# A change to a kernel

A Trainium2 kernel in Tile for eight cores. Each change is traced through the code before it is run; then its result is given, and at the end why.

## The inputs

From the reference program:

~~~python
kernel_name = 'mk_adj_resnorm_d2_adj_128_c4e846'
def setup_float32(seed: int = 0):
    np.random.seed(seed)
    _w = jnp.asarray
    def _rec_inputs():
        import jax
        import jax.numpy as jnp
        _gk = jax.random.key(0)
        x = -0.0003929 + 0.9999 * jax.random.normal(jax.random.fold_in(_gk, 1), (16, 1024, 128), jnp.float32)
        _a = jax.random.bernoulli(jax.random.fold_in(_gk, 2), 0.015625, (1024, 1024))
        _a = jnp.logical_or(_a, jnp.swapaxes(_a, -1, -2))
        _a = jnp.logical_or(_a, jnp.eye(1024, dtype=bool))
        _af = _a.astype(jnp.float32)
        _af = _af * jax.random.uniform(jax.random.fold_in(_gk, 3), (1024, 1024), jnp.float32, 0.05, 0.00012207)
        adj = _af
        return x, adj
    x, adj = _rec_inputs()
    def _L0_gnn_setup():
        import jax, jax.numpy as jnp
        import numpy as np
        key = jax.random.key(0)
        k1, k2, k3, k4 = jax.random.split(key, 4)
        B, N, F_in, F_out = (16, 8192, 128, 128)
        x = jax.random.normal(k1, (B, N, F_in), dtype=jnp.float32)
        adj = jax.random.uniform(k2, (N, N), dtype=jnp.float32) / N
        stdv = 1.0 / np.sqrt(F_in)
        weight = jax.random.uniform(k3, (F_in, F_out), dtype=jnp.float32, minval=-stdv, maxval=stdv)
        bias = jax.random.uniform(k4, (F_out,), dtype=jnp.float32, minval=-stdv, maxval=stdv)
        return {'x': x, 'adj': adj, 'weight': weight, 'bias': bias}
    _L0_gnn_all = _L0_gnn_setup()
    _L0_gnn_in = {k: v for k, v in _L0_gnn_all.items() if k in ('weight', 'bias', )}
    del _L0_gnn_all
    def _L1_gnn_setup():
        import jax, jax.numpy as jnp
        import numpy as np
        B, N, D = (32, 1024, 128)
        TIME_STEP = 5
        key = jax.random.key(0)
        ks = jax.random.split(key, 12)
        s2 = 1.0 / np.sqrt(2 * D)
        s1 = 1.0 / np.sqrt(D)
        return {'input': jax.random.normal(ks[0], (B, N, D), jnp.float32), 'in_matrix': jax.random.uniform(ks[1], (N, N), jnp.float32), 'out_matrix': jax.random.uniform(ks[2], (N, N), jnp.float32), 'w3_w': jax.random.normal(ks[3], (D, 2 * D), jnp.float32) * s2, 'w3_b': jnp.zeros((D,), jnp.float32), 'u3_w': jax.random.normal(ks[4], (D, D), jnp.float32) * s1, 'u3_b': jnp.zeros((D,), jnp.float32), 'w4_w': jax.random.normal(ks[5], (D, 2 * D), jnp.float32) * s2, 'w4_b': jnp.zeros((D,), jnp.float32), 'w5_w': jax.random.normal(ks[6], (D, 2 * D), jnp.float32) * s2, 'w5_b': jnp.zeros((D,), jnp.float32), 'u5_w': jax.random.normal(ks[7], (D, D), jnp.float32) * s1, 'u5_b': jnp.zeros((D,), jnp.float32), 'time_step': TIME_STEP}
    _L1_gnn_all = _L1_gnn_setup()
    _L1_gnn_in = {k: v for k, v in _L1_gnn_all.items() if k in ('w3_w', 'w3_b', 'u3_w', 'u3_b', 'w4_w', 'w4_b', 'w5_w', 'w5_b', 'u5_w', 'u5_b', )}
    del _L1_gnn_all
    return {
        "x": x,
        "adj": adj,
        "L0_gnn_weight": _L0_gnn_in["weight"],
        "L0_gnn_bias": _L0_gnn_in["bias"],
        "L1_gnn_w3_w": _L1_gnn_in["w3_w"],
        "L1_gnn_w3_b": _L1_gnn_in["w3_b"],
        "L1_gnn_u3_w": _L1_gnn_in["u3_w"],
        "L1_gnn_u3_b": _L1_gnn_in["u3_b"],
        "L1_gnn_w4_w": _L1_gnn_in["w4_w"],
        "L1_gnn_w4_b": _L1_gnn_in["w4_b"],
        "L1_gnn_w5_w": _L1_gnn_in["w5_w"],
        "L1_gnn_w5_b": _L1_gnn_in["w5_b"],
        "L1_gnn_u5_w": _L1_gnn_in["u5_w"],
        "L1_gnn_u5_b": _L1_gnn_in["u5_b"],
    }
def setup_inputs():
    return {k: jnp.asarray(v).astype(jnp.bfloat16) for k, v in setup_float32(0).items()}
~~~

## The kernel

This version passes the check below.

~~~python
import concourse.bass as bass
from concourse import mybir
from concourse.kernels.custom_comms.operand import get_peer_info
from concourse.libnrt import PhysicalAddress, logical_to_physical_core_id
from concourse.masks import make_identity
BF16 = mybir.dt.bfloat16
F32 = mybir.dt.float32
ACTF = mybir.ActivationFunctionType
ALU = mybir.AluOpType
ET = mybir.EngineType
N = 1024
D = 128
KB = 8
STEPS = 5
EPS = 1e-5
def rank_address(arm, rank):
    logical = arm.logical - arm.logical % 8 + rank
    return PhysicalAddress.from_phys(logical_to_physical_core_id(logical, arm.node_id_4), node_id=arm.node_id_4)
def input_shard_spec():
    return {"x": (("core_a", "core_b", "hbm"), None, None)}
def kernel(tc, ins, outs):
    nc = tc.nc
    out = outs[0]
    x = ins["x"]
    with (
        tc.sbuf_pool(name="const", bufs=1) as const,
        tc.sbuf_pool(name="work", bufs=2) as work,
        tc.sbuf_pool(name="state", bufs=1) as state,
        tc.psum_pool(name="pbig", bufs=3) as pbig,
        tc.psum_pool(name="prz", bufs=2) as prz,
        tc.psum_pool(name="phv", bufs=2) as phv,
        tc.psum_pool(name="ptr", bufs=1) as ptr,
    ):
        adjT = [const.tile([128, KB, 512], BF16, name=f"adjT{j}") for j in range(2)]
        xs = [const.tile([128, KB, D], BF16, name=f"x{b}") for b in range(2)]
        def load_adj(i):
            nc.sync.dma_start_transpose(out=adjT[i // 2][:, :, (i % 2) * 256 : (i % 2 + 1) * 256], in_=ins["adj"][i * 256 : (i + 1) * 256, :])
        w0 = const.tile([128, D], BF16, name="w0")
        brow = const.tile([1, D], BF16, name="brow")
        wsb = {}
        for k in ("w3_w", "w4_w", "w5_w", "u3_w", "u5_w"):
            wsb[k] = const.tile([128, 256 if k[0] == "w" else 128], BF16, name=k)
        load_adj(0)
        nc.sync.dma_start(out=xs[0][:], in_=x[0].rearrange("(k p) d -> p k d", p=128))
        load_adj(1)
        nc.scalar.dma_start(out=w0[:], in_=ins["L0_gnn_weight"][:, :])
        nc.scalar.dma_start(out=brow[:], in_=ins["L0_gnn_bias"].rearrange("(o d) -> o d", o=1))
        nc.sync.dma_start(out=xs[1][:], in_=x[1].rearrange("(k p) d -> p k d", p=128))
        load_adj(2)
        load_adj(3)
        for k in ("w3_w", "w4_w", "w5_w", "u3_w", "u5_w"):
            nc.sync.dma_start(out=wsb[k][:], in_=ins["L1_gnn_" + k][:, :])
        bcol = {}
        for k in ("w3_b", "w4_b", "w5_b", "u3_b", "u5_b"):
            t = const.tile([128, 1], BF16, name=k)
            nc.sync.dma_start(out=t[:], in_=ins["L1_gnn_" + k].rearrange("(p o) -> p o", o=1))
            bcol[k] = t
        ident = const.tile([128, 128], BF16, name="ident")
        make_identity(nc, ident[:])
        nident = const.tile([128, 128], BF16, name="nident")
        nc.vector.tensor_scalar(nident[:], ident[:], -1.0, None, op0=ALU.mult)
        ones = const.tile([1, 128], BF16, name="ones")
        nc.vector.memset(ones[:], 1.0)
        brow4 = const.tile([1, 4, D], BF16, name="brow4")
        for i in range(4):
            nc.vector.tensor_copy(brow4[:, i, :], brow[:])
        eps = const.tile([128, 1], F32, name="eps")
        nc.vector.memset(eps[:], EPS)
        neghalf = const.tile([128, 8], F32, name="neghalf")
        nc.vector.memset(neghalf[:], -0.5)
        center = const.tile([128, 128], BF16, name="center")
        nc.vector.tensor_scalar(center[:], ident[:], 1.0 / D, None, op0=ALU.subtract)
        bz = const.tile([128, 1], F32, name="bz")
        nc.gpsimd.tensor_add(bz[:], bcol["w3_b"][:], bcol["u3_b"][:])
        br = const.tile([128, 1], F32, name="br")
        nc.gpsimd.tensor_add(br[:], bcol["w4_b"][:], bcol["u3_b"][:])
        bh = const.tile([128, 1], F32, name="bh")
        nc.gpsimd.tensor_add(bh[:], bcol["w5_b"][:], bcol["u5_b"][:])
        wT = const.tile([128, 5, 128], BF16, name="wT")
        W4T, WDT, W5T, U3T, U5T = [wT[:, i, :] for i in range(5)]
        hN0 = [state.tile([128, KB, D], BF16, name=f"hN0_{b}") for b in range(2)]
        hN = [[state.tile([128, KB, D], BF16, name=f"hN_{b}_{i}") for i in range(2)] for b in range(2)]
        hT0 = [[state.tile([128, 512], BF16, name=f"hT0_{b}_{j}") for j in range(2)] for b in range(2)]
        curN = [hN0[0], hN0[1]]
        curT = [[hT0[b][j] for j in range(2)] for b in range(2)]
        def mm_adj(ps, src, j, ks):
            for k in ks:
                nc.tensor.matmul(ps[:], lhsT=src[:, k, :], rhs=adjT[j][:, k, :], start=(k == 0), stop=(k == KB - 1))
        wz = const.tile([128, 512], BF16, name="wz")
        nc.vector.memset(wz[:], 0.0)
        def warm(n):
            pw = phv.tile([128, 512], F32, name="hv")
            for _ in range(n):
                nc.tensor.matmul(pw[:], lhsT=wz[:, :128], rhs=wz[:], start=True, stop=True)
        mT = [[None, None], [None, None]]
        padj = [[None, None], [None, None]]
        def adj_part(b, j, half, ks=None):
            ks = ks or range(4 * half, 4 * half + 4)
            if ks[0] == 0:
                padj[b][j] = pbig.tile([128, 512], F32, name="big")
            mm_adj(padj[b][j], curN[b], j, ks)
            if ks[-1] == KB - 1:
                mT[b][j] = work.tile([128, 512], BF16, name=f"mT{j}")
                nc.scalar.activation(mT[b][j][:], padj[b][j][:], ACTF.Copy)
        G = {}
        def g1(b, j, lo=0, w=512):
            prz_t = prz.tile([128, 512], F32, name="rz")
            sl = slice(lo, lo + w)
            nc.tensor.matmul(prz_t[:, :w], lhsT=U3T, rhs=curT[b][j][:, sl], start=True, stop=False)
            nc.tensor.matmul(prz_t[:, :w], lhsT=W4T, rhs=mT[b][j][:, sl], start=False, stop=True)
            r = work.tile([128, 512], BF16, name=f"r{j}")
            nc.scalar.activation(r[:, :w], prz_t[:, :w], ACTF.Sigmoid, bias=br[:])
            G[b, j, lo] = dict(rz=prz_t, r=r)
        def g2(b, j, lo=0, w=512):
            g = G[b, j, lo]
            sl = slice(lo, lo + w)
            nc.tensor.matmul(g["rz"][:, :w], lhsT=WDT, rhs=mT[b][j][:, sl], start=False, stop=True, skip_group_check=True)
            z = work.tile([128, 512], BF16, name=f"z{j}")
            rh = work.tile([128, 512], BF16, name=f"rh{j}")
            nc.vector.tensor_mul(rh[:, :w], g["r"][:, :w], curT[b][j][:, sl])
            nc.scalar.activation(z[:, :w], g["rz"][:, :w], ACTF.Sigmoid, bias=bz[:])
            hv = phv.tile([128, 512], F32, name="hv")
            nc.tensor.matmul(hv[:, :w], lhsT=W5T, rhs=mT[b][j][:, sl], start=True, stop=False)
            g.update(z=z, rh=rh, hv=hv)
        def g3(b, j, lo=0, w=512):
            g = G[b, j, lo]
            sl = slice(lo, lo + w)
            nc.tensor.matmul(g["hv"][:, :w], lhsT=U5T, rhs=g["rh"][:, :w], start=False, stop=True)
            hvs = work.tile([128, 512], BF16, name=f"hvs{j}")
            nc.scalar.activation(hvs[:, :w], g["hv"][:, :w], ACTF.Tanh, bias=bh[:])
            d = work.tile([128, 512], BF16, name=f"d{j}")
            nc.vector.tensor_sub(d[:, :w], hvs[:, :w], curT[b][j][:, sl])
            nc.vector.tensor_mul(d[:, :w], g["z"][:, :w], d[:, :w])
            hn = work.tile([128, 512], BF16, name=f"hT_{b}_{j}")
            nc.vector.tensor_add(hn[:, :w], curT[b][j][:, sl], d[:, :w])
            g["hn"] = hn
        def g4(b, j, t):
            nc.sync.dma_start_transpose(out=hN[b][t % 2][:, 4 * j : 4 * j + 4, :], in_=G[b, j, 0]["hn"][:])
            curT[b][j] = G[b, j, 0]["hn"]
            curN[b] = hN[b][t % 2]
        everys = [state.tile([128, 8, 256], BF16, name=f"every{c}") for c in range(8)]
        E = {}
        POOLS = dict(big=pbig, rz=prz, hv=phv, tr=ptr)
        def bank(key, shape=(128, 512)):
            E[key] = POOLS[BANKS[key]].tile(list(shape), F32, name=BANKS[key])
            return E[key]
        def first(p, b, q, what, eng):
            cols = slice(256 * q, 256 * q + 256)
            half = slice(256 * (q % 2), 256 * (q % 2) + 256)
            if what == "s1":
                py = bank(p + "py")
                for k in range(KB):
                    nc.tensor.matmul(py[:, :256], lhsT=xs[b][:, k, :], rhs=adjT[q // 2][:, k, half], start=(k == 0), stop=(k == KB - 1))
            elif what == "yc":
                E[p + "yT"] = state.tile([128, 256], BF16, name=p + "yT")
                if eng == "A":
                    nc.scalar.activation(E[p + "yT"][:], E[p + "py"][:, :256], ACTF.Copy)
                else:
                    nc.vector.tensor_copy(E[p + "yT"][:], E[p + "py"][:, :256])
            elif what == "sa":
                ps = bank(p + "ps", (128, 4, 128))
                nc.tensor.matmul(ps[:, :2, :], lhsT=ident[:], rhs=xs[b][:, 2 * q : 2 * q + 2, :], start=True, stop=False)
            elif what == "sb":
                ps = E[p + "ps"]
                for i in range(2):
                    nc.tensor.matmul(ps[:, i, :], lhsT=E[p + "yT"][:, i * 128 : (i + 1) * 128], rhs=w0[:], start=False, stop=False, skip_group_check=True)
                nc.tensor.matmul(ps[:, :2, :], lhsT=ones[:], rhs=brow4[:, :2, :], start=False, stop=True)
            elif what == "bn":
                E[p + "st"] = state.tile([128, 2, 6], F32, name=p + "st")
                for i in range(2):
                    nc.vector.bn_stats(E[p + "st"][:, i, :], E[p + "ps"][:, i, :])
            elif what == "ag":
                E[p + "ag"] = state.tile([128, 2, 2], F32, name=p + "ag")
                E[p + "rs"] = state.tile([128, 2], F32, name=p + "rs")
                for i in range(2):
                    nc.vector.bn_aggr(E[p + "ag"][:, i, :], E[p + "st"][:, i, :])
            elif what == "sq":
                if eng == "A":
                    nc.scalar.activation(E[p + "rs"][:], E[p + "ag"][:, :, 1], ACTF.Sqrt, bias=eps[:])
                else:
                    nc.gpsimd.tensor_scalar(E[p + "rs"][:], E[p + "ag"][:, :, 1], EPS, None, op0=ALU.add)
                    nc.gpsimd.tensor_tensor(E[p + "rs"][:], E[p + "rs"][:], neghalf[:, :2], op=ALU.pow)
            elif what == "rc":
                nc.vector.reciprocal(E[p + "rs"][:], E[p + "rs"][:])
            elif what == "nb":
                E[p + "nb"] = state.tile([128, 2], F32, name=p + "nb")
                nc.vector.scalar_tensor_tensor(E[p + "nb"][:], E[p + "ag"][:, :, 0], -1.0, E[p + "rs"][:], op0=ALU.mult, op1=ALU.mult)
            elif what in ("n0", "n1"):
                i = int(what[1])
                dst, src = hN0[b][:, 2 * q + i, :], E[p + "ps"][:, i, :]
                scale, bias = E[p + "rs"][:, i : i + 1], E[p + "nb"][:, i : i + 1]
                if eng == "A":
                    nc.scalar.activation(dst, src, ACTF.Identity, bias=bias, scale=scale)
                else:
                    nc.vector.tensor_scalar(dst, src, scale, bias, op0=ALU.mult, op1=ALU.add)
            elif what == "tp":
                E[p + "tr"] = ptr.tile([128, 4, 128], BF16, name="tr")
                for i in range(2):
                    nc.tensor.transpose(E[p + "tr"][:, i, :], hN0[b][:, 2 * q + i, :], ident[:])
            elif what == "tc":
                dst, src = hT0[b][q // 2][:, half], E[p + "tr"][:, :2, :].rearrange("p k d -> p (k d)")
                if eng == "A":
                    nc.scalar.activation(dst, src, ACTF.Copy)
                else:
                    nc.vector.tensor_copy(dst, src)
        def weights(what, eng):
            groups = {
                "1": [
                    [("w4_w", 0, ident), ("w4_w", 1, ident)],
                    [("w3_w", 0, ident), ("w3_w", 1, ident), ("w4_w", 0, nident), ("w4_w", 1, nident)],
                    [("w5_w", 0, ident), ("w5_w", 1, ident)],
                ],
                "2": [[("u3_w", 0, ident)], [("u5_w", 0, ident)]],
            }[what[1]]
            n = len(groups)
            if what[0] == "p":
                pw = bank("pw" + what[1], (128, 4, 128))
                for g, terms in enumerate(groups):
                    for i, (name, h, rhs) in enumerate(terms):
                        nc.tensor.matmul(pw[:, g, :], lhsT=wsb[name][:, 128 * h : 128 * h + 128], rhs=rhs[:], start=(i == 0), stop=(i == len(terms) - 1))
            else:
                dst, src = wT[:, (0 if what[1] == "1" else 3) :, :][:, :n, :], E["pw" + what[1]][:, :n, :]
                if eng == "A":
                    nc.scalar.activation(dst, src, ACTF.Copy)
                else:
                    nc.vector.tensor_copy(dst, src)
        def tail_adj(p, b, j, lo, w, t, parts, i):
            if i == 0:
                E[p + "pb"] = pbig.tile([128, 512], F32, name="big")
            src = hN0[b] if t < 0 else hN[b][t % 2]
            for k in range(KB // parts * i, KB // parts * (i + 1)):
                nc.tensor.matmul(E[p + "pb"][:, :w], lhsT=src[:, k, :], rhs=adjT[j][:, k, lo : lo + w], start=(k == 0), stop=(k == KB - 1))
        def tail_copy(p, b, j, lo, w, eng):
            if w == 512 or (b, j, w) not in E:
                E[(b, j, w)] = mT[b][j] = work.tile([128, 512], BF16, name=f"mT{j}")
            dst, src = mT[b][j][:, lo : lo + w], E[p + "pb"][:, :w]
            if eng == "A":
                nc.scalar.activation(dst, src, ACTF.Copy)
            else:
                nc.vector.tensor_copy(dst, src)
        def tail_gate(p, b, j, lo, w, what, t):
            last = t == STEPS - 1
            sl = slice(lo, lo + w)
            def sb(n):
                return state.tile([128, w], BF16, name=p + n) if last else work.tile([128, 512], BF16, name=f"{n}{j}")
            if what in ("g1", "w5") and p + "h" not in E:
                E[p + "h"], E[p + "m"] = curT[b][j], mT[b][j]
            if what == "g1":
                E[p + "rz"] = prz.tile([128, 512], F32, name="rz")
            h, m = E[p + "h"][:, sl], E[p + "m"][:, sl]
            if what == "g1":
                nc.tensor.matmul(E[p + "rz"][:, :w], lhsT=U3T, rhs=h, start=True, stop=False)
                nc.tensor.matmul(E[p + "rz"][:, :w], lhsT=W4T, rhs=m, start=False, stop=True)
            elif what == "ra":
                E[p + "r"] = sb("r")
                nc.scalar.activation(E[p + "r"][:], E[p + "rz"][:, :w], ACTF.Sigmoid, bias=br[:])
            elif what == "wd":
                nc.tensor.matmul(E[p + "rz"][:, :w], lhsT=WDT, rhs=m, start=False, stop=True, skip_group_check=True)
            elif what == "za":
                E[p + "z"] = sb("z")
                nc.scalar.activation(E[p + "z"][:], E[p + "rz"][:, :w], ACTF.Sigmoid, bias=bz[:])
            elif what == "rh":
                E[p + "rh"] = sb("rh")
                nc.vector.tensor_mul(E[p + "rh"][:], E[p + "r"][:], h)
            elif what == "w5":
                E[p + "hv"] = phv.tile([128, 512], F32, name="hv")
                nc.tensor.matmul(E[p + "hv"][:, :w], lhsT=W5T, rhs=m, start=True, stop=False)
            elif what == "u5":
                nc.tensor.matmul(E[p + "hv"][:, :w], lhsT=U5T, rhs=E[p + "rh"][:], start=False, stop=True)
            elif what == "ta":
                E[p + "hvs"] = sb("hvs")
                nc.scalar.activation(E[p + "hvs"][:], E[p + "hv"][:, :w], ACTF.Tanh, bias=bh[:])
            elif what == "ds":
                E[p + "d"] = sb("d")
                nc.vector.tensor_sub(E[p + "d"][:], E[p + "hvs"][:], h)
            elif what == "dm":
                nc.vector.tensor_mul(E[p + "d"][:], E[p + "z"][:], E[p + "d"][:])
            elif what == "da":
                hn = work.tile([128, 512], BF16, name=f"hT_{b}_{j}")
                nc.vector.tensor_add(hn[:], h, E[p + "d"][:])
                curT[b][j] = hn
        def tail_turn(p, b, j, t, what):
            if what == "tp":
                E[p + "tr"] = ptr.tile([128, 4, 128], BF16, name="tr")
                for i in range(4):
                    nc.tensor.transpose(E[p + "tr"][:, i, :], curT[b][j][:, i * 128 : (i + 1) * 128], ident[:])
            else:
                nc.vector.tensor_copy(hN[b][t % 2][:, 4 * j : 4 * j + 4, :], E[p + "tr"][:])
        def tail_norm(c, g, b, j, lo, off, what):
            p = f"N{c}_"
            every = everys[c]
            src = every[:, 0, :]
            if what == "mm":
                pool = dict(big=pbig, rz=prz, hv=phv, tr=ptr)[NORM_POOLS[c]]
                ps = E[p + "ps"] = pool.tile([128, 4, 128], F32, name=NORM_POOLS[c])
                terms = [(curT[b][j], lo), (hT0[b][j], lo), (E[g + "d"], off)]
                for i in range(2):
                    for n, (t, o) in enumerate(terms):
                        nc.tensor.matmul(ps[:, i, :], lhsT=t[:, o + i : o + 256 : 2], rhs=center[:], start=(n == 0), stop=(n == 2))
                E[p + "ag"] = state.tile([128, 2, 2], F32, name=p + "ag")
                E[p + "rs"] = state.tile([128, 2], F32, name=p + "rs")
                return
            ps, ag, rs = E[p + "ps"], E[p + "ag"], E[p + "rs"]
            if what == "sq":
                sq = work.tile([128, 128], BF16, name="sq")
                nc.scalar.activation(sq[:], ps[:, 0, :], ACTF.Square, scale=D**-0.5, accum_out=ag[:, 0, 1:2])
            elif what == "bn":
                E[p + "st"] = state.tile([128, 6], F32, name=p + "st")
                nc.vector.bn_stats(E[p + "st"][:], ps[:, 1, :])
            elif what == "ag":
                nc.vector.bn_aggr(ag[:, 1, :], E[p + "st"][:])
            elif what == "pa":
                if c < POOL_NORMS:
                    nc.gpsimd.tensor_scalar(rs[:], ag[:, :, 1], EPS, None, op0=ALU.add)
                else:
                    nc.scalar.activation(rs[:], ag[:, :, 1], ACTF.Sqrt, bias=eps[:])
            elif what == "pw":
                if c < POOL_NORMS:
                    nc.gpsimd.tensor_tensor(rs[:], rs[:], neghalf[:, :2], op=ALU.pow)
                else:
                    nc.vector.reciprocal(rs[:], rs[:])
            elif what == "nm":
                nc.vector.tensor_mul(src.rearrange("p (k d) -> p k d", d=D), ps[:, :2, :], rs[:].unsqueeze(2).broadcast_to([128, 2, 128]))
            elif what == "sd":
                rows = slice(512 * j + lo, 512 * j + lo + 256)
                for arm in tc.SwitchCoreId([ET.Pool, ET.SP]):
                    r = arm.logical % 8
                    root = rank_address(arm, 0)
                    if r != 0:
                        to = get_peer_info(arm.pa, root)
                        tcc.remote_dma(every[:, r, :], src, remote_sem=tcc.sems[c], pid=to.peer_pid, routing_id=to.peer_routing_id, dma_engine_mask=to.peer_dma_mask)
                    else:
                        total = sum(get_peer_info(rank_address(arm, q), root).peer_dma_mask.bit_count() for q in range(1, 8))
                        tcc.wait_entry_barrier(synchronizes=[])
                        tcc.wait_inc(tcc.sems[c], total, acquire=[every[:, 1:, :]])
                        o = out.rearrange("(r b) n d -> b r n d", b=2)[b, :, rows, :]
                        nc.sync.dma_start(out=o.rearrange("r (p k) d -> p r (k d)", p=128), in_=every[:])
        GATES = {
            "A0": (0, 0, 0, 512, 3), "A1": (0, 1, 0, 512, 3), "B0": (1, 0, 0, 512, 3), "B1": (1, 1, 0, 512, 3),
            "LA0": (0, 0, 0, 512, 4), "LA1": (0, 1, 0, 512, 4), "LB0": (1, 0, 0, 512, 4),
            "LB10": (1, 1, 0, 256, 4), "LB11": (1, 1, 256, 256, 4),
        }
        for b, n in enumerate("AB"):
            for j in range(2):
                GATES[f"h{n}{j}"] = (b, j, 0, 512, 0)
        PRODUCTS = {
            "Bj0": (1, 0, 0, 512, 2, 2), "Bj1": (1, 1, 0, 512, 2, 2), "Aj0": (0, 0, 0, 512, 3, 2), "Aj1": (0, 1, 0, 512, 3, 2),
            "LBj0": (1, 0, 0, 512, 3, 2), "LBj10": (1, 1, 0, 256, 3, 2), "LBj11": (1, 1, 256, 256, 3, 2),
            "hAj0": (0, 0, 0, 512, -1, 4), "hAj1": (0, 1, 0, 512, -1, 4), "hBj0": (1, 0, 0, 512, -1, 4), "hBj1": (1, 1, 0, 512, -1, 4),
            "gAj0": (0, 0, 0, 512, 0, 2), "gAj1": (0, 1, 0, 512, 0, 2),
        }
        NORMS = [
            ("LA0_", 0, 0, 0, 0), ("LA0_", 0, 0, 256, 256), ("LA1_", 0, 1, 0, 0), ("LA1_", 0, 1, 256, 256),
            ("LB0_", 1, 0, 0, 0), ("LB0_", 1, 0, 256, 256), ("LB10_", 1, 1, 0, 0), ("LB11_", 1, 1, 256, 0),
        ]
        NORM_POOLS = ["tr", "big", "tr", "big", "hv", "big", "big", "big"]
        POOL_NORMS = 6
        def tail_op(name, eng, pend):
            p, what = name.rsplit("_", 1) if "_" in name else ("", name)
            if what == "tbl":
                nc.scalar.activation(scr[:], eps[:], ACTF.Sigmoid if pend is None else ACTF.Sqrt)
            elif not p:
                weights(what, eng)
            elif p[0] == "s":
                first(p + "_", int(p[1]), int(p[2]), what, eng)
            elif p == "B1p":
                tail_turn(p, pend[0], pend[1], pend[2], what)
            elif p[0] == "N":
                tail_norm(int(p[1:]), *NORMS[int(p[1:])], what)
            elif p in PRODUCTS:
                b, j, lo, w, t, parts = PRODUCTS[p]
                if what == "mc":
                    tail_copy(p + "_", b, j, lo, w, eng)
                else:
                    tail_adj(p + "_", b, j, lo, w, t, parts, int(what[1]))
            elif what in ("tp", "tc"):
                b, j, lo, w, t = GATES[p]
                tail_turn(p + "_", b, j, t, what)
            else:
                b, j, lo, w, t = GATES[p]
                tail_gate(p + "_", b, j, lo, w, what, t)
        BANKS = {
            "s00_py": "rz", "s00_ps": "hv", "s01_py": "hv", "s01_ps": "rz", "s02_py": "big", "s02_ps": "rz", "s03_py": "big", "s03_ps": "rz",
            "s10_py": "big", "s10_ps": "big", "s11_py": "big", "s11_ps": "rz", "s12_py": "big", "s12_ps": "hv", "s13_py": "hv", "s13_ps": "rz", "pw1":
            "hv", "pw2": "rz",
        }
        HEAD = """
            s00_s1:P s01_sa:P s00_sa:P s00_yc:A s00_sb:P s02_sa:P s01_s1:P s00_bn:V s00_ag:V s00_sq:A s00_rc:V s01_yc:A s11_s1:P s00_nb:V s00_n0:V
            s01_sb:P s11_yc:A s10_s1:P s01_bn:V s01_ag:V s01_sq:A s12_s1:P s01_rc:V s01_nb:V s01_n0:A s02_s1:P s12_yc:A s01_n1:A s10_yc:A s01_tp:P
            s03_sa:P s02_yc:A s03_s1:P s01_tc:A s02_sb:P s03_yc:A s10_sa:P s10_sb:P s02_bn:V s00_n1:A s03_sb:P s13_s1:P s02_ag:V s03_bn:V s02_sq:A
            s02_rc:V s03_ag:V s02_nb:V s10_bn:V s03_sq:A s00_tp:P s12_sa:P s13_yc:A s12_sb:P s10_ag:V s02_n1:A hAj0_a0:P s03_rc:V s03_nb:V s00_tc:A
            s03_n1:V hAj0_a1:P s02_n0:A s12_bn:V s10_sq:A hAj0_a2:P s03_n0:V s10_rc:V p2:P s03_tp:P s10_nb:V hAj1_a0:P c2:A s10_n0:V s12_ag:V s10_n1:A
            s11_sa:P s11_sb:P s12_sq:G s03_tc:A hBj0_a0:P s11_bn:V s10_tp:P hAj0_a3:P s11_ag:V s12_nb:V s11_sq:A s12_n0:V p1:P tbl:A s10_tc:V s11_rc:V
            s02_tp:P s11_nb:V s13_sa:P s13_sb:P hAj1_a1:P s13_bn:V hAj0_mc:A hAj1_a2:P s13_ag:V s02_tc:A c1:V s13_sq:G hAj1_a3:P s12_n1:A s11_n0:A
            hA0_w5:P s11_n1:A s12_tp:P hBj1_a0:P s13_nb:V s12_tc:V s13_n1:V hA0_g1:P hAj1_mc:V hBj0_a1:P hA0_ra:A hBj0_a2:P hA0_rh:V s11_tp:P hA1_w5:P
            s11_tc:V hA0_u5:P s13_n0:V hA0_wd:P hA0_ta:A hBj1_a1:P hA0_za:A hBj1_a2:P hA0_ds:V hBj1_a3:P hA0_dm:V s13_tp:P hA1_g1:P hBj1_mc:V
            hBj0_a3:P s13_tc:V hA1_ra:A hA0_da:V hB1_g1:P hBj0_mc:A hA1_rh:V hA1_wd:P hB1_w5:P hA1_za:A hA1_u5:P hA0_tp:P hA1_ta:A hB0_g1:P hA0_tc:V
            gAj1_a0:P hA1_ds:V hB0_ra:A hA1_dm:V hB1_ra:A hA1_da:V gAj0_a0:P hB1_rh:V hB0_rh:V hA1_tp:P hB1_u5:P hA1_tc:V hB0_w5:P hB1_ta:A hB0_u5:P
            hB0_wd:P hB0_ta:A gAj0_a1:P hB1_ds:V hB0_za:A hB0_ds:V gAj1_a1:P gAj0_mc:A hB0_dm:V hB0_da:V hB1_wd:P gAj1_mc:V hB0_tp:P hB1_za:A hB0_tc:V
            hB1_dm:V hB1_da:V
        """.split()
        TAIL = """
            A0_g1:P A0_w5:P A0_ra:A A1_g1:P A1_w5:P A0_rh:V A1_ra:A A0_wd:P A0_u5:P A0_za:A Bj0_a0:P A1_rh:V A0_ta:A A1_u5:P A0_ds:V B1p_tp:P A1_ta:A
            A1_wd:P A0_dm:V Bj1_a0:P B1p_tc:V A1_za:A A1_ds:V A1_dm:V Bj0_a1:P A0_da:V A1_da:V A0_tp:P Bj0_mc:A Bj1_a1:P A0_tc:V Aj0_a0:P Bj1_mc:V
            A1_tp:P B0_g1:P A1_tc:V B1_g1:P B0_ra:A Aj0_a1:P B1_ra:A B0_rh:V B1_rh:V B0_w5:P Aj0_mc:A B0_u5:P B0_wd:P B0_ta:A Aj1_a0:P B0_za:A B0_ds:V
            B1_w5:P B0_dm:V LA0_g1:P B0_da:V B1_u5:P LA0_ra:A B1_wd:P Aj1_a1:P B1_ta:A LA0_rh:V B1_za:A B1_ds:V LA0_w5:P Aj1_mc:V LA0_u5:P B0_tp:P
            LA0_ta:A LA0_wd:P B1_dm:V LA1_g1:P B0_tc:V LA0_za:A B1_da:V LBj0_a0:P LA0_ds:V LA1_ra:A LA0_dm:V LA1_rh:V B1_tp:P LA1_w5:P B1_tc:V
            LA1_u5:P LBj0_a1:P LA1_ta:A LA1_ds:V N0_mm:P LBj0_mc:A LA1_wd:P N0_bn:V N1_mm:P N0_sq:A N0_ag:V LA1_za:A LB0_g1:P N0_pa:G N1_bn:V N0_pw:G
            N1_sq:A N1_ag:V LB0_w5:P LA1_dm:V LB0_ra:A LBj10_a0:P N1_pa:G N0_nm:V N1_pw:G N3_mm:P LB0_rh:V N2_mm:P N3_bn:V N3_sq:A N0_sd:G N1_nm:V
            LB0_u5:P N2_sq:A LB0_wd:P N2_bn:V LB0_ta:A LBj11_a0:P N2_ag:V N3_ag:V N2_pa:G LB0_za:A LBj10_a1:P N1_sd:G LB0_ds:V N2_pw:G LBj11_a1:P
            LB0_dm:V LBj10_mc:V N3_pa:G N4_mm:P N2_nm:V N3_pw:G LB10_g1:P LBj11_mc:V N4_sq:A N5_mm:P N4_bn:V LB10_ra:A N2_sd:G N3_nm:V LB11_g1:P
            N5_sq:A LB10_w5:P N4_ag:V LB10_rh:V LB11_ra:A N4_pa:G N5_bn:V LB10_u5:P N4_pw:G N5_ag:V LB11_wd:P LB11_rh:V LB10_ta:A LB10_wd:P N3_sd:G
            LB11_za:A N4_nm:V N5_pa:G LB10_za:A LB10_ds:V LB11_w5:P N5_pw:G LB11_u5:P LB10_dm:V LB11_ta:A N6_mm:P N4_sd:G N5_nm:V tbl:A LB11_ds:V
            LB11_dm:V N6_bn:V N7_mm:P N6_ag:V N5_sd:G N6_sq:A N7_bn:V N6_pa:A N7_sq:A N7_ag:V N6_pw:V N7_pa:A N6_nm:V N7_pw:V N6_sd:G N7_nm:V N7_sd:G
        """.split()
        scr = const.tile([128, 1], F32, name="scr")
        pend = None
        with tc.manual_schedule(engines={ET.PE}):
            warm(11)
            with tc.manual_schedule(engines={ET.Activation, ET.DVE}):
                nc.scalar.activation(scr[:], eps[:], ACTF.Sqrt)
                for op in HEAD:
                    tail_op(*op.split(":"), pend)
            for b in range(2):
                curN[b] = hN[b][0]
            G[1, 1, 0] = dict(hn=curT[1][1])
            g4(1, 1, 0)
            ahead = False
            for ph in range(2, 2 * STEPS - 4):
                t, Y = ph // 2, ph % 2
                X = 1 - Y
                if not ahead:
                    g1(Y, 0)
                adj_part(X, 0, 0)
                g2(Y, 0)
                g3(Y, 0)
                g4(Y, 0, t)
                g1(Y, 1)
                adj_part(X, 1, 0)
                g2(Y, 1)
                adj_part(X, 0, 1)
                g3(Y, 1)
                adj_part(X, 1, 1, range(4, 7))
                ahead = ph < 2 * STEPS - 5
                if ahead:
                    g1(X, 0)
                adj_part(X, 1, 1, range(7, 8))
                if ahead:
                    g4(Y, 1, t)
                pend = (Y, 1, t)
        curT[1][1] = G[1, 1, 0]["hn"]
        with (
            tc.collective(replica_groups=[list(range(8))], shared_outs=[e[:] for e in everys], sems=8) as tcc,
            tc.manual_schedule(engines={ET.PE, ET.Activation, ET.DVE, ET.Pool}),
        ):
            for op in TAIL:
                tail_op(*op.split(":"), pend)
~~~

## The check

Each version is built for the chip and then run in the instruction-level simulator with its race detector on. The run must end, and the outputs must be finite and agree with the reference within bounds. A version can fail by a data race, a semaphore race, a deadlock, NaN or inf, wrong values, a read of memory that it has not written, or a refusal by the build. The simulator fills memory that was never written with NaN and refuses most reads of bytes that still belong to an earlier tile. Tile gives a tile its slot at its first write; tiles of one tag take their slots in the order in which the code first writes them, while other ready work may be reordered; a deadlock over slots is found when the kernel is built.

## Change 1, to the kernel above

~~~diff
--- before.py
+++ after.py
@@ -36,7 +36,8 @@
         def load_adj(i):
             nc.sync.dma_start_transpose(out=adjT[i // 2][:, :, (i % 2) * 256 : (i % 2 + 1) * 256], in_=ins["adj"][i * 256 : (i + 1) * 256, :])
         w0 = const.tile([128, D], BF16, name="w0")
-        brow = const.tile([1, D], BF16, name="brow")
+        bias0 = const.tile([128, D], BF16, name="bias0")
+        xb = [const.tile([128, KB, D], BF16, name=f"xb{b}") for b in range(2)]
         wsb = {}
         for k in ("w3_w", "w4_w", "w5_w", "u3_w", "u5_w"):
             wsb[k] = const.tile([128, 256 if k[0] == "w" else 128], BF16, name=k)
@@ -44,7 +45,7 @@
         nc.sync.dma_start(out=xs[0][:], in_=x[0].rearrange("(k p) d -> p k d", p=128))
         load_adj(1)
         nc.scalar.dma_start(out=w0[:], in_=ins["L0_gnn_weight"][:, :])
-        nc.scalar.dma_start(out=brow[:], in_=ins["L0_gnn_bias"].rearrange("(o d) -> o d", o=1))
+        nc.scalar.dma_start(out=bias0[:], in_=ins["L0_gnn_bias"].rearrange("(o d) -> o d", o=1).broadcast_to([128, D]))
         nc.sync.dma_start(out=xs[1][:], in_=x[1].rearrange("(k p) d -> p k d", p=128))
         load_adj(2)
         load_adj(3)
@@ -59,11 +60,6 @@
         make_identity(nc, ident[:])
         nident = const.tile([128, 128], BF16, name="nident")
         nc.vector.tensor_scalar(nident[:], ident[:], -1.0, None, op0=ALU.mult)
-        ones = const.tile([1, 128], BF16, name="ones")
-        nc.vector.memset(ones[:], 1.0)
-        brow4 = const.tile([1, 4, D], BF16, name="brow4")
-        for i in range(4):
-            nc.vector.tensor_copy(brow4[:, i, :], brow[:])
         eps = const.tile([128, 1], F32, name="eps")
         nc.vector.memset(eps[:], EPS)
         neghalf = const.tile([128, 8], F32, name="neghalf")
@@ -157,14 +153,13 @@
                     nc.scalar.activation(E[p + "yT"][:], E[p + "py"][:, :256], ACTF.Copy)
                 else:
                     nc.vector.tensor_copy(E[p + "yT"][:], E[p + "py"][:, :256])
-            elif what == "sa":
+            elif what == "xb":
+                nc.gpsimd.tensor_add(xb[b][:, 2 * q : 2 * q + 2, :], xs[b][:, 2 * q : 2 * q + 2, :], bias0[:].unsqueeze(1).broadcast_to([128, 2, D]))
+            elif what == "sb":
                 ps = bank(p + "ps", (128, 4, 128))
-                nc.tensor.matmul(ps[:, :2, :], lhsT=ident[:], rhs=xs[b][:, 2 * q : 2 * q + 2, :], start=True, stop=False)
-            elif what == "sb":
-                ps = E[p + "ps"]
                 for i in range(2):
-                    nc.tensor.matmul(ps[:, i, :], lhsT=E[p + "yT"][:, i * 128 : (i + 1) * 128], rhs=w0[:], start=False, stop=False, skip_group_check=True)
-                nc.tensor.matmul(ps[:, :2, :], lhsT=ones[:], rhs=brow4[:, :2, :], start=False, stop=True)
+                    nc.tensor.matmul(ps[:, i, :], lhsT=E[p + "yT"][:, i * 128 : (i + 1) * 128], rhs=w0[:], start=(i == 0), stop=False, skip_group_check=True)
+                nc.tensor.matmul(ps[:, :2, :], lhsT=ident[:], rhs=xb[b][:, 2 * q : 2 * q + 2, :], start=False, stop=True, skip_group_check=True)
             elif what == "bn":
                 E[p + "st"] = state.tile([128, 2, 6], F32, name=p + "st")
                 for i in range(2):
@@ -343,6 +338,7 @@
         for b, n in enumerate("AB"):
             for j in range(2):
                 GATES[f"h{n}{j}"] = (b, j, 0, 512, 0)
+        DMA_TURNED = ("hA0", "hA1", "hB0", "hB1", "A0", "A1")
         PRODUCTS = {
             "Bj0": (1, 0, 0, 512, 2, 2), "Bj1": (1, 1, 0, 512, 2, 2), "Aj0": (0, 0, 0, 512, 3, 2), "Aj1": (0, 1, 0, 512, 3, 2),
             "LBj0": (1, 0, 0, 512, 3, 2), "LBj10": (1, 1, 0, 256, 3, 2), "LBj11": (1, 1, 256, 256, 3, 2),
@@ -353,8 +349,8 @@
             ("LA0_", 0, 0, 0, 0), ("LA0_", 0, 0, 256, 256), ("LA1_", 0, 1, 0, 0), ("LA1_", 0, 1, 256, 256),
             ("LB0_", 1, 0, 0, 0), ("LB0_", 1, 0, 256, 256), ("LB10_", 1, 1, 0, 0), ("LB11_", 1, 1, 256, 0),
         ]
-        NORM_POOLS = ["tr", "big", "tr", "big", "hv", "big", "big", "big"]
-        POOL_NORMS = 6
+        NORM_POOLS = ["tr", "hv", "tr", "big", "big", "big", "big", "big"]
+        POOL_NORMS = 8
         def tail_op(name, eng, pend):
             p, what = name.rsplit("_", 1) if "_" in name else ("", name)
             if what == "tbl":
@@ -364,7 +360,7 @@
             elif p[0] == "s":
                 first(p + "_", int(p[1]), int(p[2]), what, eng)
             elif p == "B1p":
-                tail_turn(p, pend[0], pend[1], pend[2], what)
+                nc.sync.dma_start_transpose(out=hN[1][pend[2] % 2][:, 4:8, :], in_=curT[1][1][:])
             elif p[0] == "N":
                 tail_norm(int(p[1:]), *NORMS[int(p[1:])], what)
             elif p in PRODUCTS:
@@ -375,43 +371,46 @@
                     tail_adj(p + "_", b, j, lo, w, t, parts, int(what[1]))
             elif what in ("tp", "tc"):
                 b, j, lo, w, t = GATES[p]
+                if p in DMA_TURNED:
+                    nc.sync.dma_start_transpose(out=hN[b][t % 2][:, 4 * j : 4 * j + 4, :], in_=curT[b][j][:])
+                    return
                 tail_turn(p + "_", b, j, t, what)
             else:
                 b, j, lo, w, t = GATES[p]
                 tail_gate(p + "_", b, j, lo, w, what, t)
         BANKS = {
-            "s00_py": "rz", "s00_ps": "hv", "s01_py": "hv", "s01_ps": "rz", "s02_py": "big", "s02_ps": "rz", "s03_py": "big", "s03_ps": "rz",
-            "s10_py": "big", "s10_ps": "big", "s11_py": "big", "s11_ps": "rz", "s12_py": "big", "s12_ps": "hv", "s13_py": "hv", "s13_ps": "rz", "pw1":
-            "hv", "pw2": "rz",
+            "s00_py": "rz", "s00_ps": "big", "s01_py": "hv", "s01_ps": "rz", "s02_py": "rz", "s02_ps": "rz", "s03_py": "big", "s03_ps": "hv",
+            "s10_py": "rz", "s10_ps": "big", "s11_py": "big", "s11_ps": "hv", "s12_py": "hv", "s12_ps": "rz", "s13_py": "big", "s13_ps": "big", "pw1":
+            "big", "pw2": "rz",
         }
         HEAD = """
-            s00_s1:P s01_sa:P s00_sa:P s00_yc:A s00_sb:P s02_sa:P s01_s1:P s00_bn:V s00_ag:V s00_sq:A s00_rc:V s01_yc:A s11_s1:P s00_nb:V s00_n0:V
-            s01_sb:P s11_yc:A s10_s1:P s01_bn:V s01_ag:V s01_sq:A s12_s1:P s01_rc:V s01_nb:V s01_n0:A s02_s1:P s12_yc:A s01_n1:A s10_yc:A s01_tp:P
-            s03_sa:P s02_yc:A s03_s1:P s01_tc:A s02_sb:P s03_yc:A s10_sa:P s10_sb:P s02_bn:V s00_n1:A s03_sb:P s13_s1:P s02_ag:V s03_bn:V s02_sq:A
-            s02_rc:V s03_ag:V s02_nb:V s10_bn:V s03_sq:A s00_tp:P s12_sa:P s13_yc:A s12_sb:P s10_ag:V s02_n1:A hAj0_a0:P s03_rc:V s03_nb:V s00_tc:A
-            s03_n1:V hAj0_a1:P s02_n0:A s12_bn:V s10_sq:A hAj0_a2:P s03_n0:V s10_rc:V p2:P s03_tp:P s10_nb:V hAj1_a0:P c2:A s10_n0:V s12_ag:V s10_n1:A
-            s11_sa:P s11_sb:P s12_sq:G s03_tc:A hBj0_a0:P s11_bn:V s10_tp:P hAj0_a3:P s11_ag:V s12_nb:V s11_sq:A s12_n0:V p1:P tbl:A s10_tc:V s11_rc:V
-            s02_tp:P s11_nb:V s13_sa:P s13_sb:P hAj1_a1:P s13_bn:V hAj0_mc:A hAj1_a2:P s13_ag:V s02_tc:A c1:V s13_sq:G hAj1_a3:P s12_n1:A s11_n0:A
-            hA0_w5:P s11_n1:A s12_tp:P hBj1_a0:P s13_nb:V s12_tc:V s13_n1:V hA0_g1:P hAj1_mc:V hBj0_a1:P hA0_ra:A hBj0_a2:P hA0_rh:V s11_tp:P hA1_w5:P
-            s11_tc:V hA0_u5:P s13_n0:V hA0_wd:P hA0_ta:A hBj1_a1:P hA0_za:A hBj1_a2:P hA0_ds:V hBj1_a3:P hA0_dm:V s13_tp:P hA1_g1:P hBj1_mc:V
-            hBj0_a3:P s13_tc:V hA1_ra:A hA0_da:V hB1_g1:P hBj0_mc:A hA1_rh:V hA1_wd:P hB1_w5:P hA1_za:A hA1_u5:P hA0_tp:P hA1_ta:A hB0_g1:P hA0_tc:V
-            gAj1_a0:P hA1_ds:V hB0_ra:A hA1_dm:V hB1_ra:A hA1_da:V gAj0_a0:P hB1_rh:V hB0_rh:V hA1_tp:P hB1_u5:P hA1_tc:V hB0_w5:P hB1_ta:A hB0_u5:P
-            hB0_wd:P hB0_ta:A gAj0_a1:P hB1_ds:V hB0_za:A hB0_ds:V gAj1_a1:P gAj0_mc:A hB0_dm:V hB0_da:V hB1_wd:P gAj1_mc:V hB0_tp:P hB1_za:A hB0_tc:V
-            hB1_dm:V hB1_da:V
+            s00_s1:P s02_xb:G s00_yc:V s00_xb:G s01_s1:P s03_xb:G s00_sb:P s01_yc:A s00_bn:V s11_s1:P s10_xb:G s00_ag:V s01_xb:G s00_sq:A s10_s1:P
+            s00_rc:V s12_xb:G s00_nb:V s11_xb:G s02_s1:P s13_xb:G s10_yc:A s00_n0:A s00_n1:A s10_sb:P s02_yc:V s00_tp:P s01_sb:P s10_bn:V s00_tc:A
+            s02_sb:P s03_s1:P s10_ag:V s01_bn:V s10_sq:A s01_ag:V s10_rc:V s12_s1:P s10_nb:V s02_bn:V s10_n0:A s11_yc:A s02_ag:V s02_sq:A s11_sb:P
+            s01_sq:A s13_s1:P s10_n1:A s11_bn:V s03_yc:A s01_rc:V s12_yc:A s02_rc:V s02_nb:V s10_tp:P s02_n1:V s03_sb:P s13_yc:A s10_tc:V p1:P
+            s02_n0:A s03_bn:V hAj0_a0:P s11_ag:V s01_nb:V s11_sq:A s01_n1:V s01_n0:A s02_tp:P hAj1_a0:P s11_rc:V s02_tc:A s11_nb:V s11_n1:V s11_n0:A
+            hAj0_a1:P s03_ag:V c1:V hAj1_a1:P s03_sq:A tbl:A s03_rc:V hAj0_a2:P s03_nb:V s03_n1:V s12_sb:P s03_n0:V hAj1_a2:P s12_bn:V s01_tp:P p2:P
+            s12_ag:V hAj0_a3:P s01_tc:A s12_sq:G hAj1_a3:P hAj0_mc:A s03_tp:P s13_sb:P c2:A s12_nb:V s12_n1:V hBj1_a0:P s12_n0:V hBj1_a1:P s03_tc:V
+            hAj1_mc:V hA0_g1:P s13_bn:V hA0_w5:P hA0_ra:A s12_tp:P s13_ag:V hA1_g1:P s13_sq:G s12_tc:A hA0_rh:V hA1_w5:P hA1_ra:A s11_tp:P hA0_wd:P
+            hA0_u5:P s11_tc:A hA1_rh:V hA1_wd:P hA0_za:A hBj0_a0:P s13_nb:V s13_n1:V hA0_ta:A hBj0_a1:P s13_n0:V hA1_za:A hBj0_a2:P hA0_ds:V hA1_u5:P
+            hA0_dm:V hBj0_a3:P hA1_ta:A hA0_da:V s13_tp:P hBj1_a2:P hBj0_mc:A hA1_ds:V hBj1_a3:P hA1_dm:V hB0_g1:P hA1_da:V hA0_tc:S hBj1_mc:A
+            s13_tc:V hB0_w5:P hB0_ra:A hB1_w5:P hB1_g1:P hB0_rh:V hB0_wd:P hA1_tc:S hB1_ra:A hB0_u5:P gAj0_a0:P hB0_ta:A hB1_rh:V hB0_za:A hB0_ds:V
+            gAj0_a1:P hB0_dm:V hB0_da:V hB1_wd:P gAj0_mc:A hB1_u5:P gAj1_a0:P hB1_ta:A hB1_za:A hB1_ds:V hB0_tc:S gAj1_a1:P hB1_dm:V hB1_da:V
+            gAj1_mc:A
         """.split()
         TAIL = """
-            A0_g1:P A0_w5:P A0_ra:A A1_g1:P A1_w5:P A0_rh:V A1_ra:A A0_wd:P A0_u5:P A0_za:A Bj0_a0:P A1_rh:V A0_ta:A A1_u5:P A0_ds:V B1p_tp:P A1_ta:A
-            A1_wd:P A0_dm:V Bj1_a0:P B1p_tc:V A1_za:A A1_ds:V A1_dm:V Bj0_a1:P A0_da:V A1_da:V A0_tp:P Bj0_mc:A Bj1_a1:P A0_tc:V Aj0_a0:P Bj1_mc:V
-            A1_tp:P B0_g1:P A1_tc:V B1_g1:P B0_ra:A Aj0_a1:P B1_ra:A B0_rh:V B1_rh:V B0_w5:P Aj0_mc:A B0_u5:P B0_wd:P B0_ta:A Aj1_a0:P B0_za:A B0_ds:V
-            B1_w5:P B0_dm:V LA0_g1:P B0_da:V B1_u5:P LA0_ra:A B1_wd:P Aj1_a1:P B1_ta:A LA0_rh:V B1_za:A B1_ds:V LA0_w5:P Aj1_mc:V LA0_u5:P B0_tp:P
-            LA0_ta:A LA0_wd:P B1_dm:V LA1_g1:P B0_tc:V LA0_za:A B1_da:V LBj0_a0:P LA0_ds:V LA1_ra:A LA0_dm:V LA1_rh:V B1_tp:P LA1_w5:P B1_tc:V
-            LA1_u5:P LBj0_a1:P LA1_ta:A LA1_ds:V N0_mm:P LBj0_mc:A LA1_wd:P N0_bn:V N1_mm:P N0_sq:A N0_ag:V LA1_za:A LB0_g1:P N0_pa:G N1_bn:V N0_pw:G
-            N1_sq:A N1_ag:V LB0_w5:P LA1_dm:V LB0_ra:A LBj10_a0:P N1_pa:G N0_nm:V N1_pw:G N3_mm:P LB0_rh:V N2_mm:P N3_bn:V N3_sq:A N0_sd:G N1_nm:V
-            LB0_u5:P N2_sq:A LB0_wd:P N2_bn:V LB0_ta:A LBj11_a0:P N2_ag:V N3_ag:V N2_pa:G LB0_za:A LBj10_a1:P N1_sd:G LB0_ds:V N2_pw:G LBj11_a1:P
-            LB0_dm:V LBj10_mc:V N3_pa:G N4_mm:P N2_nm:V N3_pw:G LB10_g1:P LBj11_mc:V N4_sq:A N5_mm:P N4_bn:V LB10_ra:A N2_sd:G N3_nm:V LB11_g1:P
-            N5_sq:A LB10_w5:P N4_ag:V LB10_rh:V LB11_ra:A N4_pa:G N5_bn:V LB10_u5:P N4_pw:G N5_ag:V LB11_wd:P LB11_rh:V LB10_ta:A LB10_wd:P N3_sd:G
-            LB11_za:A N4_nm:V N5_pa:G LB10_za:A LB10_ds:V LB11_w5:P N5_pw:G LB11_u5:P LB10_dm:V LB11_ta:A N6_mm:P N4_sd:G N5_nm:V tbl:A LB11_ds:V
-            LB11_dm:V N6_bn:V N7_mm:P N6_ag:V N5_sd:G N6_sq:A N7_bn:V N6_pa:A N7_sq:A N7_ag:V N6_pw:V N7_pa:A N6_nm:V N7_pw:V N6_sd:G N7_nm:V N7_sd:G
+            A0_g1:P A0_w5:P A0_ra:A A1_g1:P A1_w5:P A0_rh:V A1_ra:A A0_wd:P A0_u5:P A0_za:A A1_rh:V A1_wd:P Bj0_a0:P B1p_tc:S A0_ta:A A1_za:A A0_ds:V
+            A1_u5:P Bj1_a0:P A0_dm:V A1_ta:A A0_da:V A1_ds:V Bj0_a1:P A1_dm:V A1_da:V Bj1_a1:P A0_tc:S Bj0_mc:A B0_g1:P Bj1_mc:V A1_tc:S Aj0_a0:P
+            B0_ra:A B0_rh:V B1_w5:P Aj0_a1:P B1_g1:P Aj0_mc:A B0_w5:P B1_ra:A B0_u5:P B0_wd:P B0_ta:A Aj1_a0:P B1_rh:V B0_za:A B0_ds:V B1_u5:P B0_dm:V
+            LA0_g1:P B1_ta:A B0_da:V B1_wd:P LA0_ra:A Aj1_a1:P B1_ds:V B1_za:A LA0_rh:V LA0_w5:P Aj1_mc:A B1_dm:V LA0_u5:P B0_tp:P B1_da:V LA0_ta:A
+            LA0_wd:P B0_tc:V LA1_g1:P LA0_za:A LA0_ds:V LBj0_a0:P LA1_ra:A LA0_dm:V LA1_rh:V B1_tp:P LA1_w5:P B1_tc:V LA1_u5:P LA1_wd:P LA1_ta:A
+            LBj0_a1:P LA1_za:A LA1_ds:V N0_mm:P LA1_dm:V LBj0_mc:A N1_mm:P N0_bn:V N0_sq:A LB0_g1:P N0_ag:V N1_bn:V N1_sq:A N0_pa:G N1_ag:V LB0_w5:P
+            N0_pw:G LB0_ra:A LBj10_a0:P N1_pa:G N3_mm:P N0_nm:V N1_pw:G LB0_rh:V N2_mm:P N3_sq:A N3_bn:V N0_sd:G LB0_u5:P N1_nm:V N2_sq:A LB0_wd:P
+            N2_bn:V LB0_ta:A LBj10_a1:P N2_ag:V N3_ag:V N2_pa:G LB0_za:A LBj11_a0:P LB0_ds:V N2_pw:G LBj10_mc:V LBj11_a1:P LB0_dm:V N1_sd:G LB10_g1:P
+            N2_nm:V N3_pa:G N4_mm:P LBj11_mc:V N3_pw:G LB10_ra:A LB10_w5:P N4_bn:V N4_sq:A LB11_g1:P LB10_rh:V N2_sd:G LB10_wd:P N3_nm:V LB11_ra:A
+            LB10_u5:P N4_ag:V LB10_ta:A N5_mm:P N4_pa:G LB10_za:A N4_pw:G LB10_ds:V LB11_w5:P N5_bn:V N5_sq:A LB11_wd:P LB10_dm:V N3_sd:G N4_nm:V
+            LB11_za:A N6_mm:P N5_ag:V LB11_rh:V N5_pa:G LB11_u5:P N5_pw:G N6_bn:V N6_sq:A LB11_ta:A N6_ag:V N4_sd:G N5_nm:V N6_pa:G LB11_ds:V N6_pw:G
+            LB11_dm:V N7_mm:P N5_sd:G N6_nm:V N7_bn:V N7_sq:A N7_ag:V N7_pa:G N6_sd:G N7_pw:G N7_nm:V N7_sd:G
         """.split()
         scr = const.tile([128, 1], F32, name="scr")
         pend = None
@@ -426,28 +425,29 @@
             G[1, 1, 0] = dict(hn=curT[1][1])
             g4(1, 1, 0)
             ahead = False
-            for ph in range(2, 2 * STEPS - 4):
-                t, Y = ph // 2, ph % 2
-                X = 1 - Y
-                if not ahead:
-                    g1(Y, 0)
-                adj_part(X, 0, 0)
-                g2(Y, 0)
-                g3(Y, 0)
-                g4(Y, 0, t)
-                g1(Y, 1)
-                adj_part(X, 1, 0)
-                g2(Y, 1)
-                adj_part(X, 0, 1)
-                g3(Y, 1)
-                adj_part(X, 1, 1, range(4, 7))
-                ahead = ph < 2 * STEPS - 5
-                if ahead:
-                    g1(X, 0)
-                adj_part(X, 1, 1, range(7, 8))
-                if ahead:
-                    g4(Y, 1, t)
-                pend = (Y, 1, t)
+            with tc.manual_schedule(engines={ET.DVE}):
+                for ph in range(2, 2 * STEPS - 4):
+                    t, Y = ph // 2, ph % 2
+                    X = 1 - Y
+                    if not ahead:
+                        g1(Y, 0)
+                    adj_part(X, 0, 0)
+                    g2(Y, 0)
+                    g3(Y, 0)
+                    g4(Y, 0, t)
+                    g1(Y, 1)
+                    adj_part(X, 1, 0)
+                    g2(Y, 1)
+                    adj_part(X, 0, 1)
+                    g3(Y, 1)
+                    adj_part(X, 1, 1, range(4, 7))
+                    ahead = ph < 2 * STEPS - 5
+                    if ahead:
+                        g1(X, 0)
+                    adj_part(X, 1, 1, range(7, 8))
+                    if ahead:
+                        g4(Y, 1, t)
+                    pend = (Y, 1, t)
         curT[1][1] = G[1, 1, 0]["hn"]
         with (
             tc.collective(replica_groups=[list(range(8))], shared_outs=[e[:] for e in everys], sems=8) as tcc,
~~~

### Trace

1. The hunks in order.
- `brow` becomes `bias0` [128, D], and `xb` is two [128, KB, D] tiles.
- The bias DMA broadcasts over 128 partitions. `ones` and `brow4` go.
- `sa` goes. `xb` is added on gpsimd. `sb` allocates `ps`, and its start flags move.
- `DMA_TURNED` sends hA0, hA1, hB0, hB1, A0 and A1 to `dma_start_transpose`. `B1p` does the same.
- `NORM_POOLS`, `POOL_NORMS = 8`, `BANKS`, `HEAD` and `TAIL` are rewritten.
- The middle loop is put under a manual DVE schedule.

2. Bias operands. `bias0` is written by the scalar queue's DMA before any `xb` op. The source repeats one DRAM row, and the Trainium skill on DMA allows a source to repeat. `nc.gpsimd.tensor_add(xb..., xs..., bias0[:].unsqueeze(1).broadcast_to([128, 2, D]))` has SBUF operands only, so GpSimd may run it. The shapes are [128,2,128] on all three. Remaining uses of `ones`, `brow` or `brow4`: none in the new `sb`. Growth is about 4 KiB per partition, less what was removed, so it is small.

3. Does every `sb` find its `xb`? HEAD gives xb for s02, s00, s03, s10, s01, s12, s11, s13. The sb order is s00, s10, s01, s02, s11, s03, s12, s13, and each xb stands earlier in the list. All eight are present.

4. Accumulation in `sb`. At i=0, `start=True` on ps[:,0,:] clears the written-bits of the whole 2 KiB bank. At i=1, start=False on ps[:,1,:] finds clear bits and overwrites. The identity matmul then finds the bits set in both columns and adds xb. The Trainium skill on PSUM gives this as the rule: first_mm on the first matmul only, with disjoint columns. `ps` is [128,4,128] F32, exactly one bank. The result is x + bias + y·w0. Rounding x + bias to bf16 costs about 2^-9 relative, of the order of the rounding of hN0 to bf16. That closes as a value question.

5. HEAD slots, `rz` (2). s00_py, s10_py; s02_py needs s00_yc:V, listed earlier. s01_ps needs s10_yc:A, earlier. s02_ps needs s02_yc:V, earlier. s12_ps and pw2 need s02_n1/n0 and s01_n1/n0, all before `s12_sb` and `p2`. hA0_g1 takes pw2's slot (c2:A before) or s12_ps's. hA1_g1 takes the other, with s12_n1 and s12_n0 before it. hB0_g1 and hB1_g1 need hA0_za and hA1_za, both earlier.

6. HEAD slots, `big` (3). s00_ps, s11_py and s10_ps fill it. s03_py needs s00_n0/n1, listed before s03_s1. s13_py needs s11_yc, before s13_s1. pw1 needs s10_n1, earlier. hAj0 needs s03_yc; hAj1 needs s13_yc; both earlier. s13_ps needs c1, earlier than s13_sb. hBj1 needs hAj0_mc; hBj0 needs hAj1_mc:V; both earlier. gAj0 and gAj1 follow s13_n0, hBj0_mc and hBj1_mc.

7. HEAD slots, `hv` (2) and `tr` (1). hv: the warm tile, s01_py, then s12_py; s11_ps after s01_yc; s03_ps after s12_yc; hA0_w5 and hA1_w5 after the s11 and s03 norms; hB0_w5 and hB1_w5 after hA0_ta and hA1_ta. tr: s00, s10, s02, s01, s03, s12, s11, s13, each tc standing before the next tp. Because every dependence points backward in one list, the PE, ACT and DVE orders cannot form a cycle here.

8. HEAD data order. hAj0_a1 reads chunks 2,3: s01_n1 and s01_n0 are earlier. a2 reads s02's chunks; a3 comes after s03_n0. hBj0_a3 and hBj1_a3 come after s13_n0. `sq:A` tiles s00, s10, s02, s01, s11 and s03 each have an `rc`; s12 and s13 use G with pow and have none, which is right. For every gate ra precedes wd and wd precedes za. hB1_w5 comes before hB1_g1, but `if what in ("g1", "w5")` fills h and m, and hBj1_mc precedes it.

9. DMA turns. `hA0_tc` stands after hA0_da, so curT[0][0] is the new tile; t=0 gives hN[0][0], chunks 0-3. hA1_tc follows hA1_da. gAj0_a0 (k 0-3) and gAj0_a1 (k 4-7) come after them in code. hB0_tc follows hB0_da; hB1 is turned by the kept `g4(1, 1, 0)`, before the loop. No orphan tp for these names remains.

10. Middle loop. ph runs 2,3,4,5, giving (t,Y) = (1,0),(1,1),(2,0),(2,1). The DVE order is now program order: rh, then sub, mul, add. In ph 2, g2 writes rh after g1's r; nothing on DVE waits for a later DVE op. At ph 5 `ahead` is False, so pend=(1,1,2).

11. TAIL turns. `B1p` writes hN[1][0] chunks 4-7 from `curT[1][1]`, set just above to G[1,1,0]["hn"]. Bj0_a0 and Bj1_a0 read k 0-3; Bj0_a1 and Bj1_a1 come later than B1p_tc. A0_tc precedes Aj0_a0, and A1_tc precedes Aj0_a1; both write hN[0][1], the index PRODUCTS t=3 reads. B0 and B1 still use PE pairs before LBj0_a0 and LBj0_a1.

12. TAIL slots. tr: B0, B1, N0, then N2 with N0_nm before it. hv: A0, A1; B1_w5 and B0_w5 after the two ta ops; LA0 after B0_ta; LA1 after B1_ta; N1 after LA0_ta; LB0 after LA1_ta; LB10 after LB0_ta; LB11 after N1_nm. big: LBj10, N3, LBj11; N4 after LBj10_mc; N5 after LBj11_mc; N6 after N3_nm; N7 after N4_nm. rz: B0 after A0_za, B1 after A1_za, LA0 after B0_za, LA1 after B1_za, LB0 after LA0_za, LB10 after LA1_za, LB11 after LB0_za. All stand earlier in the list.

13. Norms. With `POOL_NORMS = 8`, N6 and N7 do add and pow on Pool with SBUF operands; `neghalf[:, :2]` fits. For each c, sq and ag come before pa, pw before nm, nm before sd. N6_mm follows LB10_dm; N7_mm follows LB11_dm. Eight sd ops appear, one per semaphore, so totals per `tcc.sems[c]` are unchanged. Dropping `tbl:A` in TAIL is harmless, since no Sqrt remains there.

14. Transposes beside remote writes. Is a transpose now in flight with a send? Three DMA transposes run inside the collective scope. On each core A1_tc precedes N0_sd through Aj0_a1, Aj0_mc, LA0_g1 and N0_mm, so its own sends follow its transposes. Data sends go only to rank 0, which sends no data back, so the cores' data writes close no cycle as in the Trainium skill on hangs. How the collective's entry signals are ordered against them is not printed.

15. Weighing. No slot cycle, missing writer or wrong flag was found. The riskiest new access is the identity matmul adding xb after the split start, closed by the bank-wide clear at i=0. Residual risk lies in the transposes inside the collective. The forecast is a pass.

Verdict before the run: it passes the check (chance of passing: 83 in 100).

### Result

The version failed with a data race.

~~~text
   bass_rust.RaceCondition: Serialization hazard on a cycle of cores: each core sends the next a remote DMA, all can be in flight at once, and on each core one crossbar transpose can be in flight together with the DMA that arrives and the one it sends.
   core 0 > core 1: I-899 (complete once core 1's semaphore $255 >= 8); core 1's transpose I-962 (complete once core 1's semaphore $119 >= 64)
   core 1 > core 0: I-899 (complete once core 0's semaphore $255 >= 6); core 0's transpose I-962 (complete once core 0's semaphore $119 >= 64)
~~~

## Trying a fix

The message pairs two senders: core 0's I-899, complete at core 1's `$255 >= 8`, and core 1's I-899, complete at core 0's `$255 >= 6`. On each core transpose I-962 (that core's `$119 >= 64`) can overlap both. Data goes only to rank 0, so I-899 is likely the entry signal of `tc.collective`, which step 14 left open. I-962 is likely one of `B1p_tc:S`, `A0_tc:S`, `A1_tc:S`. The change's `dma_start_transpose` in the `B1p` branch, and `A0`, `A1` in `DMA_TURNED`, put these three inside the scope, after the signal; nothing there waits for its arrival at a peer. A repair must order every transpose before its core's signal. Opening the collective after `A1_tc:S`, the last of the three, covers all and keeps the DMA turns; returning to PE turns would undo them.

~~~diff
--- before.py
+++ after.py
@@ -450,8 +450,12 @@
                     pend = (Y, 1, t)
         curT[1][1] = G[1, 1, 0]["hn"]
+        cut = TAIL.index("A1_tc:S") + 1
+        with tc.manual_schedule(engines={ET.PE, ET.Activation, ET.DVE, ET.Pool}):
+            for op in TAIL[:cut]:
+                tail_op(*op.split(":"), pend)
         with (
             tc.collective(replica_groups=[list(range(8))], shared_outs=[e[:] for e in everys], sems=8) as tcc,
             tc.manual_schedule(engines={ET.PE, ET.Activation, ET.DVE, ET.Pool}),
         ):
-            for op in TAIL:
+            for op in TAIL[cut:]:
                 tail_op(*op.split(":"), pend)
~~~

All three transposes now precede the collective in the code, as the loop's transposes do in the passing kernel, and Tile keeps a later send behind them. The remaining turns, B0 and B1, use the PE. No `sd` lies before the cut, so `tcc` is not needed there. No tile or slot is added and first writes keep their order. The risks are the boundary between two manual blocks, and an entry signal that is not held behind earlier transposes. Chance of passing: 83 in 100.

The patched version passed the check.

The run confirms that with all three turns before the collective the detector reports no cycle; the patched version was not run on a chip. It does not separately show which instruction I-899 or I-962 is. The try's sentence that a repair must order every transpose before its core's signal is too strict: making the transposes wait until the arriving signals have landed would also keep the two apart. The patch cures the fault and keeps the DMA turns. It gives up the overlap of the entry signals with the first part of `TAIL`. No other place needs mending: the remaining turns, B0 and B1, use the PE.

## Why change 1 failed

The deciding rule is that a remote write which only raises a semaphore counts like one that carries data: it closes a cycle of cores when, on each core, one crossbar transpose can be in flight with the write that arrives and the one that leaves. The message states the cycle, and the Trainium skill's page on hangs gives the rule for trn2 as a working model.

Before the change, B1p, A0 and A1 were turned by `nc.tensor.transpose` and a copy, so no crossbar transpose stood inside the collective.

Such a cycle can end in a hard DMA hang. A chip run could be harmed (not run).

The trace in hindsight. Step 14 reached the place and left it open. It said "the cores' data writes close no cycle" and set the entry signals aside as "not printed". The page on hangs counts writes "whether they carry data or only raise a semaphore", so the direction of the `every` sends could not settle it.

The printed code shows `tc.collective(...)` opening before `for op in TAIL`, a call to `tcc.wait_entry_barrier(synchronizes=[])`, which points to entry signals among the cores, and three `:S` ops inside. No printed line makes those transposes wait until the signals have landed.

Step 14's chain from A1_tc through N0_mm orders only the later `N0_sd`; entry signals need none of that data. Step 15 then listed the same place as residual risk and still forecast a pass.

The patched version leaves the slot and data orders of steps 5 to 12 as they stood, and it passes.

To carry over. When a change puts a DMA transpose inside a collective's scope, check every remote write of that scope, entry signals that only raise a semaphore included, for an order against the transposes of the core that sends it and of the core that receives it. A cycle of cores is broken when on one of its cores no transpose can be in flight together with both the write that arrives and the one that leaves.
